# A change to a kernel

A Trainium2 kernel in raw Bass. Each change is traced through the code before it is run; then its result is given, and at the end why.

## The inputs

From the reference program:

~~~python
kernel_name = 'mk_gnn_ffn_d1_gnn_r8_d28e84'
~~~

The reference program's inputs, by name, type and shape:

~~~text
x: float32 [12500, 256]
src: int32 [200000]
dst: int32 [200000]
edge_weight: float32 [200000]
L0_gnn_bn_gamma: float32 [256]
L0_gnn_bn_beta: float32 [256]
L0_gnn_W: float32 [1024, 256]
L0_gnn_b: float32 [1024]
L0_ffn_Wr: float32 [256, 8]
L0_ffn_br: float32 [8]
L0_ffn_W1: float32 [8, 256, 256]
L0_ffn_b1: float32 [8, 256]
L0_ffn_g1: float32 [8, 256]
L0_ffn_be1: float32 [8, 256]
L0_ffn_m1: float32 [8, 256]
L0_ffn_v1: float32 [8, 256]
L0_ffn_W2: float32 [8, 256, 256]
L0_ffn_b2: float32 [8, 256]
L0_ffn_g2: float32 [8, 256]
L0_ffn_be2: float32 [8, 256]
L0_ffn_m2: float32 [8, 256]
L0_ffn_v2: float32 [8, 256]
L0_ffn_Wo: float32 [8, 256, 256]
L0_ffn_bo: float32 [8, 256]
~~~

## The kernel

This version passes the check below. Parts that the changes do not touch are left out, as marked.

~~~python
from contextlib import ExitStack
import concourse.bass as bass
from concourse import mybir
F32 = mybir.dt.float32
F32R = mybir.dt.float32r
I32 = mybir.dt.int32
U16 = mybir.dt.uint16
ALU = mybir.AluOpType
ACT = mybir.ActivationFunctionType
AX = mybir.AxisListType.X
P = 128
D = 256
KD = D // P
GROUP = 512
TG = GROUP // P
# ... lines 16 to 18 left out
NACC = 4
UN = 8
HALF = 4
WIN = 64
PAIR = 2
# ... lines 24 to 29 stand in the diff
def in_turns(eng, n, bufs, *ops):
    assert n % bufs == 1
    most = max(lag for lag, _ in ops)
    def one(j, buf):
        for lag, op in ops:
            back, b = (buf - lag) // bufs, (buf - lag) % bufs
            g = bufs * (j + back) + b
            if not isinstance(j, int) or 0 <= g < n:
                op(j + back, b, g)
    first = 1 - (-most // bufs)
    for g in range(bufs * first):
        one(g // bufs, g % bufs)
    with eng.Fori(first, n // bufs) as j:
        for buf in range(bufs):
            one(j, buf)
    for g in range(n - 1, n + most):
        one(g // bufs, g % bufs)
def fixed(eng, value):
    return value if isinstance(value, int) else eng.snap(value)
def alone(eng, passed):
    eng.sem_inc(passed, 1)
class Stage:
# ... lines 52 to 63 left out
    def sb(self, name, shape, dt=F32):
        return self.ctx.enter_context(self.nc.sbuf_tensor(name, shape, dt))
    def ps(self, name, shape):
        return self.ctx.enter_context(self.nc.psum_tensor(name, shape, F32))
    def sem(self, name):
        self.semaphores.append(self.nc.alloc_semaphore(name=name))
        return self.semaphores[-1]
    def sems(self, name, n):
        return [self.sem(f"{name}{i}") for i in range(n)]
def setup_programs(nc, T, S):
    wl = S.sb("w_rows", [P, T.OC, D])
    ones = S.sb("ones_sq", [P, P])
    ps = S.ps("ps_w", [P, 2, GROUP])
    vectors_loaded, w_loaded, zeroed, ones_set, consts, ident_ready, zero_stored, turned, copied = [
        S.sem(n) for n in ("vectors_loaded", "w_loaded", "zeroed", "ones_set", "consts", "ident_ready",
                           "zero_stored", "turned", "copied")]
    def sync(sp):
        sp.dma_start(wl[:, :, :], T.W.rearrange("(o p) d -> p o d", p=P)).then_inc(w_loaded, 16)
        with nc.allow_non_contiguous_dma(reason="two vectors of 256 as columns"):
            sp.dma_start(T.gam[:, :], T.gamma.rearrange("(k p) -> p k", p=P)).then_inc(vectors_loaded, 16)
            sp.dma_start(T.bet[:, :], T.beta.rearrange("(k p) -> p k", p=P)).then_inc(vectors_loaded, 16)
# ... lines 85 to 91 stand in the diff
    def gpsimd(pool):
        pool.memset(ones[:, :], 1.0).then_inc(ones_set, 1)
        pool.memset(T.zeros[:, :], 0.0).then_inc(zeroed, 1)
        pool.wait_ge(ones_set, 1)
# ... lines 96 to 107 stand in the diff
            .then_inc(consts, 1)
        pool.iota(T.unrank[:, :].bitcast(I32), [[0, 1]], base=(127 - 63) << 23, channel_multiplier=1 << 23) \
# ... lines 110 to 116 stand in the diff
        for o in range(T.OC):
            if o >= 2:
                pe.wait_ge(copied, o - 1)
            for k in range(KD):
                last = pe.transpose(ps[:, o % 2, k * P:(k + 1) * P], wl[:, o, k * P:(k + 1) * P],
                                    T.ident[:, :])
# ... lines 123 to 129 stand in the diff
                     ps[:, o % 2, 0:D].rearrange("p (k n) -> p k n", k=KD)).then_inc(copied, 1)
    return sync, gpsimd, tensor, scalar, consts
def edge_programs(nc, T, S):
    B = T.EDGE_BLOCKS
    L = PAIR * P
# ... lines 135 to 137 left out
    assert full == B - 1 and 0 < rest < L and whole < P - 1 and T.N + P < 1 << 15
# ... lines 139 to 141 left out
    row16 = S.sb("edge_rows16", [P, B, PAIR, 2, P], U16)
    least, base = S.sb("edge_least", [P, B]), S.sb("edge_base", [P, B])
# ... lines 144 to 147 left out
    ps_small = S.ps("ps_small", [P, GROUP])
    (padded, src_loaded, dst_loaded, w_loaded, filled, step, turned, copied, base_ready, base_stored, base_loaded,
     small, row16_ready, rows_stored) = [
        S.sem("e_" + n) for n in ("padded", "src_loaded", "dst_loaded", "w_loaded", "filled", "step", "turned",
# ... lines 152 to 169 left out
    def sync(sp):
        sp.wait_ge(row16_ready, 2)
        sp.dma_start(T.rows16.rearrange("(b c s) f e -> c b (s f e)", c=P, s=PAIR),
                     row16[:, :, :, :, :].rearrange("p b s f e -> p b (s f e)")).then_inc(rows_stored, 16)
# ... lines 174 to 178 left out
        sp.wait_ge(rows_stored, 16)
    def vector(dve):
        dve.memset(srci[:, full, :], T.N).then_inc(padded, 1)
# ... lines 182 to 185 left out
        dve.tensor_scalar(fields[:, DST], dsti[:, :, :], BANDS * T.N - 1, None, ALU.min).then_inc(step, 1)
        dve.wait_ge(src_loaded, 48)
        dve.tensor_scalar(fields[:, SRC], srci[:, :, :], T.N, None, ALU.min).then_inc(step, 1)
# ... lines 189 to 191 left out
        dve.tensor_scalar(base[:, :], least[:, :], BANDS * T.N - WIN, None, ALU.min).then_inc(step, 1)
        dve.wait_ge(step, 4)
        dve.tensor_tensor(rel[:, :, :], fields[:, DST],
                          base[:, :].rearrange("p (b a) -> p b a", a=1).to_broadcast([P, B, L]),
                          ALU.subtract).then_inc(step, 1)
# ... lines 197 to 206 left out
        dve.tensor_scalar(T.flags[:, 0:1], flag_f[:, 0:1], T.N, None, ALU.is_ge).then_inc(step, 1)
        dve.tensor_scalar(T.flags[:, 1:2], flag_f[:, 1:2], WIN, None, ALU.is_ge).then_inc(step, 1)
        dve.wait_ge(step, 9)
    def gpsimd(pool):
# ... lines 211 to 213 left out
        pool.tensor_scalar(row16[:, :, :, 1, :], rel[:, :, :].rearrange("p b (s e) -> p b s e", s=PAIR),
                           float(WIN), None, ALU.min).then_inc(row16_ready, 1)
    def tensor(pe):
        pe.wait_ge(filled, 2)
        pe.wait_ge(w_loaded, 48)
        pe.transpose(ps_small[0:B, 0:P], base[:, :], T.ident[:, :]).then_inc(small, 1)
# ... lines 220 to 241 left out
def vector_programs(nc, T, S, consts, consts_set):
# ... lines 243 to 249 left out
    wr_hi, wr_lo, v_loaded, step, std_ready, turned, wr_loaded, bias_loaded = [
        S.sem(n) for n in ("wr_hi", "wr_lo", "vec_loaded", "vec_step", "vec_std", "vec_turned", "wr_loaded",
# ... lines 252 to 262 left out
    def vector(dve):
        dve.wait_ge(wr_hi, 1)
        dve.tensor_tensor(T.wr[:, :, 1, :], wr[:, :, :], T.wr[:, :, 0, :].bitcast(F32), ALU.subtract).then_inc(wr_lo, 1)
# ... lines 266 to 271 left out
        for i in range(2):
            dve.tensor_tensor(sh[:, i, :], v[:, 5 * i, :], v[:, 5 * i + 3, :], ALU.subtract).then_inc(step, 1)
# ... lines 274 to 283 left out
    def scalar(act):
        act.wait_ge(wr_loaded, 16)
        act.copy(T.wr[:, :, 0, :], wr[:, :, :]).then_inc(wr_hi, 1)
        act.wait_ge(v_loaded, 160)
        act.wait_ge(consts, consts_set)
# ... lines 289 to 291 left out
    def tensor(pe):
        pe.wait_ge(step, 9)
        for i in range(2):
            pe.transpose(ps[:, 2 * i, :], sc[:, i, :], T.ident[0:R, 0:R])
            last = pe.transpose(ps[:, 2 * i + 1, :], sh[:, i, :], T.ident[0:R, 0:R])
        last.then_inc(turned, 1)
    return sync, finish, tensor, scalar, vector
def stage_setup(nc, T):
# ... lines 300 to 314 stand in the diff
                edge_gpsimd(pool)
            @block.tensor
            def _(pe):
                setup_tensor(pe)
                edge_tensor(pe)
                vector_tensor(pe)
            @block.scalar
            def _(act):
                setup_scalar(act)
                edge_scalar(act)
                vector_scalar(act)
            @block.vector
            def _(dve):
                edge_vector(dve)
                vector_vector(dve)
def zero_rows(sp, T, acc, row, done):
    sp.dma_start(acc[bass.ds(row, GROUP), :].rearrange("(p t) d -> p (t d)", t=TG), T.zeros[:, :]).then_inc(done, 16)
def stage_norm(nc, T):
    NB = 4
    with Stage(nc) as S:
        xin = S.sb("ln_x", [P, NB, TG, D])
        xl = S.sb("ln_y", [P, NB, TG, D])
        stats = S.sb("ln_stats", [P, NB, TG, 6])
        mv = S.sb("ln_mv", [P, NB, TG, 2])
        std = S.sb("ln_std", [P, NB, TG, 1])
        rstd = S.sb("ln_rstd", [P, NB, TG, 1])
        ps = S.ps("ps_ln", [P, NB * KD, GROUP])
        col_stats = S.sb("bn_stats", [P, KD, T.NG, 6])
# ... lines 343 to 347 left out
        zero_stored, passed, sp_passed = [S.sem(n) for n in ("n_zero_stored", "n_passed", "n_sp_passed")]
        step, col_std_ready = S.sem("bn_step"), S.sem("bn_std_ready")
        with nc.Block() as block:
            @block.sync
            def _(sp):
                def load(j, buf, g):
                    nt, np = T.tiles(g)
                    row = fixed(sp, T.first_row(g))
                    zero_row = 0 if isinstance(g, int) and g == 0 else row + GROUP
                    wait_turns(sp, y_ready[buf], j)
# ... lines 358 to 367 stand in the diff
                    nt, np = T.tiles(g)
                    pool.wait_ge(x_ready[buf], 16 * (j + 1))
                    pool.dma_start(T.group_rows(T.acc[0], T.first_row(g), g), xin[0:np, buf, 0:nt, :]) \
                        .then_inc(x_copied[buf], 16)
                in_turns(pool, T.NG, NB, (0, copy_x))
                for buf in range(NB):
                    pool.wait_ge(x_copied[buf], 16 * (T.NG // NB + (buf == 0)))
            @block.vector
            def _(dve):
                def measure(j, buf, g):
                    nt, np = T.tiles(g)
# ... lines 379 to 420 left out
                dve.tensor_tensor(T.bn_shift[:, :], T.bet[:, :], tmp[:, :, 0], ALU.subtract).then_inc(step, 1)
# ... lines 422 to 426 left out
            def _(pe):
                def turn(j, buf, g):
                    nt, np = T.tiles(g)
                    pe.wait_ge(y_ready[buf], j + 1)
                    wait_turns(pe, bank_copied[buf], KD * j)
                    for k in range(KD):
                        for t in range(nt):
                            last = pe.transpose(ps[:, KD * buf + k, t * np:(t + 1) * np],
                                                xl[0:np, buf, t, k * P:(k + 1) * P], T.ident[0:np, 0:np])
                        last.then_inc(turned[buf], 1)
                in_turns(pe, T.NG, NB, (0, turn))
            @block.scalar
            def _(act):
                def root(j, buf, g):
                    nt, np = T.tiles(g)
                    act.wait_ge(var_ready[buf], j + 1)
                    act.activation(std[0:np, buf, 0:nt, :], mv[0:np, buf, 0:nt, 1:2], ACT.Sqrt,
                                   bias=T.eps_ln[0:np, :]).then_inc(std_ready[buf], 1)
                def copy_out(j, buf, g):
                    nt, np = T.tiles(g)
                    for k in range(KD):
                        act.wait_ge(turned[buf], KD * j + k + 1)
                        act.copy(T.xt[:, k, bass.ds(T.first_row(g), nt * np)].rearrange("f (p t) -> f t p", t=nt),
                                 ps[:, KD * buf + k, 0:nt * np].rearrange("f (t p) -> f t p", t=nt)) \
                            .then_inc(bank_copied[buf], 1)
                in_turns(act, T.NG, NB, (0, root), (1, copy_out))
                act.wait_ge(step, 2)
                act.activation(col_std[:, :, :], col_mv[:, :, 1:2], ACT.Sqrt, bias=T.eps_ln[:, :]).then_inc(col_std_ready, 1)
def stage_table(nc, T, extra):
    tag = "x_" if extra else ""
    per = [T.NG // 2 + 1, T.NG // 2]
    with Stage(nc) as S:
        pos = S.sb(tag + "elu_pos", [P, 2, KD, GROUP])
# ... lines 460 to 470 stand in the diff
                run(0, (0, 0))
                return
            flag = eng.value_load(T.flags[0:1, 0:1], min_val=0, max_val=1)
            with eng.If(flag):
                for band in range(1, BANDS):
                    run(band, [(band - 1) * per[0], (band - 1) * per[1]])
        with nc.Block() as block:
            @block.scalar
            def _(act):
                def run(band, before):
                    def exponential(j, par, g):
                        turn = before[par] + j
                        nt, np = T.tiles(g)
                        w = nt * np
                        cols = bass.ds(T.first_row(g), w)
                        wait_turns(act, elu_ready[par], turn)
                        for k in range(KD):
                            last = act.activation(neg[:, par, k, 0:w], T.xt[:, k, cols], ACT.Relu,
                                                  bias=T.bn_neg[:, KD + k:KD + k + 1], scale=T.bn_neg[:, k:k + 1])
                        last.then_inc(neg_ready[par], 1)
# ... lines 491 to 503 stand in the diff
                def run(band, before):
                    def combine(j, par, g):
                        turn = before[par] + j
                        nt, np = T.tiles(g)
                        w = nt * np
                        cols = bass.ds(T.first_row(g), w)
                        wait_turns(dve, elu_ready[par], turn)
                        for k in range(KD):
                            last = dve.tensor_scalar(pos[:, par, k, 0:w], T.xt[:, k, cols], T.bn_scale[:, k:k + 1],
                                                     T.bn_shift[:, k:k + 1], ALU.mult, ALU.add)
                        last.then_inc(pos_step[par], 1)
                        dve.wait_ge(pos_step[par], 2 * turn + 1)
                        dve.tensor_scalar(pos[:, par, :, 0:w], pos[:, par, :, 0:w], 0.0, -1.0, ALU.max, ALU.add) \
                            .then_inc(pos_step[par], 1)
                        dve.wait_ge(pos_step[par], 2 * turn + 2)
                        dve.wait_ge(exp_ready[par], turn + 1)
                        wait_turns(dve, products[par], 2 * turn)
                        dve.tensor_tensor(xe[:, par, :, 0:w], neg[:, par, :, 0:w], pos[:, par, :, 0:w], ALU.add) \
                            .then_inc(elu_ready[par], 1)
                    def add_bias(j, par, g):
                        turn = before[par] + j
# ... lines 525 to 531 stand in the diff
                            dve.tensor_tensor(rows[0:np, par, tiles, :],
                                              ps[0:np, 2 * par + i, 0:nt // 2 * D].rearrange("p (t d) -> p t d", d=D),
# ... lines 534 to 551 stand in the diff
                    def multiply(j, par, g):
                        turn = before[par] + j
                        nt, np = T.tiles(g)
                        pe.wait_ge(elu_ready[par], turn + 1)
                        wait_turns(pe, bank_read[par], 2 * turn)
                        for i in range(2):
                            for n in range(nt // 2):
                                t = i * nt // 2 + n
                                for k in range(KD):
                                    last = pe.matmul(ps[0:np, 2 * par + i, n * D:(n + 1) * D],
                                                     xe[:, par, k, t * np:(t + 1) * np],
                                                     T.wt[:, k, band * D:(band + 1) * D],
                                                     start=(k == 0), stop=(k == KD - 1))
                            last.then_inc(products[par], 1)
                    in_turns(pe, T.NG, 2, (0, multiply))
                bands(pe, run)
            @block.sync
            def _(sp):
                def run(band, before):
                    def store(j, par, g):
                        turn = before[par] + j
                        nt, np = T.tiles(g)
                        row = T.first_row(g)
                        zero_row = 0 if isinstance(g, int) and g == 0 else row + GROUP
# ... lines 576 to 584 stand in the diff
                        sp.wait_ge(stored[par], 16 * (before[par] + per[par]))
                bands(sp, run)
                if not extra:
                    sp.wait_ge(zero_stored, 16 * T.NG)
def stage_messages(nc, T):
    ROUNDS = T.CHUNKS // UN
    NH = UN // HALF
    NB = 4
    PIECE, RAWS = 4, 4
    SPLIT_FROM = 5
    C = D + 2
    with Stage(nc) as S:
# ... lines 597 to 605 stand in the diff
        later = S.sb("later", [P, NH, HALF])
        own = S.sb("own_target", [P, NH, HALF])
        away = S.sb("away", [P, NH, HALF])
        target = S.sb("target_row", [P, NH, HALF], I32)
        rowi = S.sb("table_row_i", [P, NH, HALF], I32)
        ps_rows = S.ps("ps_rows", [P, NB, GROUP])
        ps_sum = S.ps("ps_sum", [P, NB, GROUP])
        ranked, zero_col = S.sem("ranked"), S.sem("zero_col")
# ... lines 614 to 617 left out
        rows_ready, spread_ready, same_ready, rows_out, hi_ready, sum_ready, added = [
            S.sems(n, UN) for n in ("rows_ready", "spread_ready", "same_ready", "rows_out", "hi_ready",
                                    "sum_ready", "added")]
        passed = S.sem("m_passed")
        raw_piece = S.sb("raw_piece", [P, RAWS, PIECE, D])
        piece_loaded, piece_hi, piece_split = S.sems("piece_loaded", RAWS), S.sem("piece_hi"), S.sem("piece_split")
        def run(windows):
            def slots():
                return [(u, u // HALF, u % HALF, u % NB, u // NB) for u in range(UN)]
# ... lines 627 to 651 left out
            def sync(sp):
# ... lines 653 to 660 left out
                def load(r, u, h, i, bank, n):
                    if i == 0:
                        chunk = r * UN + h * HALF
                        if not isinstance(chunk, int):
                            chunk = sp.snap(chunk)
                        wait_turns(sp, same_ready[HALF * h + HALF - 1], r)
                        sp.dma_start(row16[:, h, :, :, :].rearrange("p c f e -> p (c f e)"),
                                     T.rows16[bass.ds(chunk, HALF), :, :].rearrange("(a c) f e -> a (c f e)", a=1)
                                     .to_broadcast([P, HALF * 2 * P])).then_inc(row16_loaded[h], 16)
                    if windows and i % PAIR == 0:
                        w = u // PAIR
# ... lines 672 to 680 stand in the diff
                    if i:
                        return
                    wait_turns(act, rows_read[NB - 1], PB * r + h - 1)
                    act.copy(edge[:, h, :, :], T.edges[:, NH * r + h, :, :]).then_inc(edge_ready[h], 1)
                def weight_rows(r, u, h, i, bank, n):
# ... lines 686 to 689 left out
                    act.activation(w_hi[:, u, 0:D], ps_rows[:, bank, 0:D], ACT.Copy, scale=edge[:, h, WGT, i:i + 1]) \
                        .then_inc(hi_ready[u], 1)
                def sum_out(r, u, h, i, bank, n):
                    act.wait_ge(sum_ready[u], r + 1)
                    wait_turns(act, added[u], 16 * r)
                    act.copy(sums[:, u, 0:D + 1], ps_sum[:, bank, 0:D + 1]).then_inc(sum_copied[bank], 1)
                def piece_high(c):
                    n = piece_of(c, SPLIT_FROM)
                    if n is not None:
                        act.wait_ge(piece_loaded[n % RAWS], 16 * (n // RAWS + 1))
                        act.copy(pieces[n][1][0], raw_piece[:, n % RAWS, :, :]).then_inc(piece_hi, 1)
                rounds(act, (0, fetch), (1, weight_rows), (6, sum_out), beside=piece_high)
            def tensor(pe):
                def bring_rows(r, u, h, i, bank, n):
                    wait_turns(pe, rows_read[bank], PB * r + n)
                    if windows:
                        pe.wait_ge(spread_ready[u], r + 1)
                        if i % PAIR == 0:
                            pe.wait_ge(rows_ready[u], 16 * (r + 1))
                        mm = pe.matmul(ps_rows[:, bank, 0:D], spread[:, u, :], win[:, u // PAIR, :],
# ... lines 710 to 718 stand in the diff
                    pe.wait_ge(same_ready[u], r + 1)
                    pe.wait_ge(rows_read[bank], PB * r + n + 1)
                    pe.matmul(ps_sum[:, bank, 0:C], same[:, u, :], w_hi[:, u, :], start=True, stop=False)
                    pe.matmul(ps_sum[:, bank, 0:C], same[:, u, :], w_lo[:, u, :], start=False, stop=True) \
                        .then_inc(sum_ready[u], 1)
# ... lines 724 to 726 left out
            def vector(dve):
                def compare(r, u, h, i, bank, n):
                    if i == 0:
                        dve.wait_ge(edge_ready[h], r + 1)
                        dve.wait_ge(row16_loaded[h], 16 * (r + 1))
                        if not windows:
                            for k in range(HALF):
                                wait_turns(dve, rows_ready[HALF * h + k], 16 * r)
# ... lines 735 to 741 stand in the diff
                                      ALU.is_equal).then_inc(same_ready[u], 1)
                def keep(r, u, h, i, bank, n):
                    if i == 0:
                        wait_turns(dve, target_ready[h], r)
                        dve.tensor_copy(own[:, h, :], edge[:, h, SRC, :]).then_inc(own_ready[h], 1)
                        dve.tensor_tensor(away[:, h, :], T.spare[:, :], edge[:, h, SRC, :], ALU.subtract) \
                            .then_inc(away_ready[h], 1)
                def weight_low(r, u, h, i, bank, n):
                    dve.wait_ge(hi_ready[u], r + 1)
                    dve.scalar_tensor_tensor(out=w_lo[:, u, 0:D], in0=ps_rows[:, bank, 0:D],
                                             scalar=edge[:, h, WGT, i:i + 1], in1=w_hi[:, u, 0:D].bitcast(F32),
                                             op0=ALU.mult, op1=ALU.subtract).then_inc(rows_read[bank], 1)
                def targets(r, u, h, i, bank, n):
                    if i < HALF - 1:
                        return
                    for _, hh, _, b, m in slots():
                        if hh == h:
                            dve.wait_ge(sum_copied[b], PB * r + m + 1)
                    ranks = sums[:, HALF * h:HALF * (h + 1), D]
# ... lines 761 to 767 left out
                    for k in range(HALF):
                        wait_turns(dve, added[HALF * h + k], 16 * r)
                    dve.tensor_tensor(target[:, h, :], away[:, h, :], own[:, h, :], ALU.add) \
                        .then_inc(target_ready[h], 1)
                def piece_low(c):
                    n = piece_of(c, SPLIT_FROM)
                    if n is not None:
                        hi, lo = pieces[n][1]
                        dve.wait_ge(piece_hi, n + 1)
                        dve.tensor_tensor(lo, raw_piece[:, n % RAWS, :, :], hi.bitcast(F32), ALU.subtract) \
                            .then_inc(piece_split, 1)
                rounds(dve, (0, compare), (7, targets), (3, keep), (3, weight_low), beside=piece_low)
            def gpsimd(pool):
                def gather(r, u, h, i, bank, n):
                    if i == 0:
# ... lines 783 to 789 stand in the diff
                    if i == 0:
                        pool.wait_ge(target_ready[h], r + 1)
                    if u < NACC:
                        wait_turns(pool, added[u + NACC], 16 * r)
# ... lines 794 to 796 left out
                    pool.indirect_dma_start(T.acc[u % NACC], bass.IndirectOffsetOnAxis(ap=target[:, h, i:i + 1], axis=0),
# ... lines 798 to 800 left out
                else:
                    rounds(pool, (0, gather), (UN, add))
                for u in range(UN):
                    pool.wait_ge(added[u], 16 * ROUNDS)
            return sync, scalar, tensor, vector, gpsimd
        one_by_one = run(False)
        by_window = run(True)
# ... lines 808 to 813 left out
        with nc.Block() as block:
            @block.sync
            def _(sp):
                either(sp, 0)
            @block.scalar
            def _(act):
                act.copy(w_hi[:, :, D:D + 1], T.rank[:, :].rearrange("p (a b) -> p a b", a=1).to_broadcast([P, UN, 1])) \
                    .then_inc(ranked, 1)
                either(act, 1)
            @block.tensor
            def _(pe):
                either(pe, 2)
            @block.vector
            def _(dve):
                zero = T.zeros[:, 0:2 * UN].rearrange("p (u c) -> p u c", u=UN)
                dve.tensor_copy(w_hi[:, :, D + 1:C], zero[:, :, 0:1])
                dve.tensor_copy(w_lo[:, :, D:C], zero).then_inc(zero_col, 1)
                either(dve, 3)
            @block.gpsimd
            def _(pool):
                either(pool, 4)
def stage_mixture(nc, T):
# ... lines 836 to 838 left out
    with Stage(nc) as S:
# ... lines 840 to 858 left out
        x_loaded, y_ready, stored = [S.sems(n, 2) for n in ("mx_loaded", "my_ready", "m_stored")]
# ... lines 860 to 862 left out
        passed = S.sem("mix_passed")
        (stats_done, var_ready, std_ready, rstd_ready, xl_ready, tr_ready, tr_hi, tr_read, lg_ready, gate_step, exp_ready,
         gate_ready, gate_turned, gate_t_ready, bo_ready, bo_added, l2_done, l3_done) = [
            S.sem("m_" + n) for n in ("stats_done", "var_ready", "std_ready", "rstd_ready", "xl_ready", "tr_ready",
# ... lines 867 to 878 left out
        assert [u[0] for s in range(STEPS) for u in units(s)] == list(range(PER))
# ... lines 880 to 897 left out
        with nc.Block() as block:
            @block.sync
            def _(sp):
                def load(j, par, g):
                    nt, np = T.tiles(g)
                    row = fixed(sp, T.first_row(g))
                    wait_turns(sp, stored[par], 16 * j)
                    sp.dma_start(y[0:np, par, 0:nt, :], T.group_rows(T.acc[0], row, g)).then_inc(x_loaded[par], 16)
                    for k in range(NACC - 1):
                        wait_turns(sp, part_added[k], g)
                        sp.dma_start(part[0:np, k, 0:nt, :], T.group_rows(T.acc[k + 1], row, g)) \
                            .then_inc(part_loaded[k], 16)
                def store(j, par, g):
                    nt, np = T.tiles(g)
                    row = fixed(sp, T.first_row(g))
                    for i in range(2):
                        sp.wait_ge(o_added[i], EX * (g + 1))
                    sp.dma_start(T.group_rows(T.out, row, g), y[0:np, par, 0:nt, :]).then_inc(stored[par], 16)
                load(0, 0, 0)
                load(0, 1, 1)
                for par in range(2):
                    store(0, par, par)
                    load(1, par, par + 2)
                with sp.Fori(1, T.NG // 2 - 1) as j:
                    for par in range(2):
                        store(j, par, 2 * j + par)
                        load(j + 1, par, 2 * j + par + 2)
                n = T.NG // 2 - 1
                store(n, 0, 2 * n)
                load(n + 1, 0, 2 * n + 2)
                store(n, 1, 2 * n + 1)
                store(n + 1, 0, 2 * n + 2)
                sp.wait_ge(stored[1], 16 * (n + 1))
                sp.wait_ge(stored[0], 16 * (n + 2))
            @block.gpsimd
            def _(pool):
                def add_parts(j, par, g):
                    nt, np = T.tiles(g)
                    pool.wait_ge(x_loaded[par], 16 * (j + 1))
                    for k in range(NACC - 1):
                        pool.wait_ge(part_loaded[k], 16 * (g + 1))
                        if k:
                            pool.wait_ge(part_added[k - 1], g + 1)
                        pool.tensor_tensor(y[0:np, par, 0:nt, :], y[0:np, par, 0:nt, :], part[0:np, k, 0:nt, :], ALU.add) \
                            .then_inc(part_added[k], 1)
                in_turns(pool, T.NG, 2, (0, add_parts))
            @block.tensor
            def _(pe):
# ... lines 946 to 986 left out
                def step(s, j, par, g):
# ... lines 988 to 1006 left out
                    if s >= 2:
# ... lines 1008 to 1011 left out
                        for i in range(2):
                            wait_turns(pe, o_added[i], EX * g + e)
                            for n in range(nt // 2):
                                t = i * nt // 2 + n
                                rows = slice(t * np, (t + 1) * np)
# ... lines 1017 to 1022 left out
            def _(act):
                def prepare(k, j, par, g):
# ... lines 1025 to 1030 left out
                    if k in (4, 5):
                        act.wait_ge(tr_ready, 2 * g + (k - 4) + 1)
                        act.copy(xhi[:, par, k - 4, 0:w], tr[:, 0:w]).then_inc(tr_hi, 1)
                    if k == 7:
                        act.wait_ge(gate_step, 4 * g + 4)
                        act.activation(lg[0:np, 0:nt, :], lg[0:np, 0:nt, :], ACT.Exp).then_inc(exp_ready, 1)
# ... lines 1037 to 1070 left out
            def _(dve):
                def prepare(k, j, par, g):
                    nt, np = T.tiles(g)
                    w = nt * np
                    tiles = slice(0, nt)
                    def wide(a):
                        return a.to_broadcast([np, nt, EX])
                    if k == 3:
# ... lines 1079 to 1089 left out
                        dve.reciprocal(rstd[0:np, tiles, :], std[0:np, tiles, :]).then_inc(rstd_ready, 1)
# ... lines 1091 to 1096 left out
                    if k in (4, 5):
                        dve.wait_ge(tr_hi, 2 * g + (k - 4) + 1)
                        dve.tensor_tensor(xlo[:, par, k - 4, 0:w], tr[:, 0:w], xhi[:, par, k - 4, 0:w].bitcast(F32),
                                          ALU.subtract).then_inc(tr_read, 1)
                    if k == 6:
# ... lines 1102 to 1110 left out
                        dve.tensor_reduce(red[0:np, 0, tiles, :], logits, AX, ALU.max).then_inc(gate_step, 1)
# ... lines 1112 to 1114 left out
                    if k == 7:
                        dve.wait_ge(exp_ready, 3 * g + 1)
                        dve.tensor_reduce(red[0:np, 1, tiles, :], lg[0:np, tiles, :], AX, ALU.add).then_inc(exp_ready, 1)
                        dve.wait_ge(exp_ready, 3 * g + 2)
                        dve.reciprocal(red[0:np, 2, tiles, :], red[0:np, 1, tiles, :]).then_inc(exp_ready, 1)
                        dve.wait_ge(exp_ready, 3 * g + 3)
# ... lines 1121 to 1157 left out
def gnn_and_mixture(nc, a, out):
    T = Tensors()
    T.x, T.src, T.dst, T.ew, T.gamma, T.beta, T.W, T.b = [a[n] for n in INPUTS[:8]]
    T.Wr, T.br, T.W1, T.W2, T.Wo, T.bo = [a["L0_ffn_" + n] for n in ("Wr", "br", "W1", "W2", "Wo", "bo")]
    T.vec_inputs = [a["L0_ffn_" + n] for n in ("b1", "g1", "be1", "m1", "v1", "b2", "g2", "be2", "m2", "v2")]
    T.out = out
    T.N, T.E, T.EX = T.x.shape[0], T.src.shape[0], T.Wr.shape[1]
    T.OC = T.W.shape[0] // P
    T.NG = (T.N + GROUP - 1) // GROUP
    assert T.NG % 2 == 1 and T.x.shape[1] == D and T.W.shape[0] == BANDS * D
    T.REST = T.N - (T.NG - 1) * GROUP
    assert T.REST % 2 == 0 and T.REST <= 2 * P
    T.first_row = lambda g: T.N - T.REST if isinstance(g, int) and g == 0 else (g - 1) * GROUP
    T.tiles = lambda g: (2, T.REST // 2) if isinstance(g, int) and g == 0 else (TG, P)
    def group_rows(a, row, g):
        nt, np = T.tiles(g)
        return a[bass.ds(row, nt * np), :].rearrange("(p t) d -> p t d", t=nt)
    T.group_rows = group_rows
# ... lines 1176 to 1189 stand in the diff
        T.base_row = K.sb("base_row", [1, T.EDGE_BLOCKS * P], I32)
        T.flags = K.sb("flags", [1, 2], I32)
        T.edges = K.sb("edges", [P, T.EDGE_BLOCKS * P * PAIR // HALF, FIELDS, HALF])
        T.wr = K.sb("wr_parts", [P, KD, 2, T.EX], F32R)
        T.br_bc, T.bo_sb = K.sb("br_bc", [P, T.EX]), K.sb("bo_sb", [T.EX, D])
        T.vec_cols = K.sb("vec_cols", [P, 4, T.EX * KD])
        with Stage(nc) as G:
            T.gam, T.bet = G.sb("gamma", [P, KD]), G.sb("beta", [P, KD])
            T.bn_scale, T.bn_shift, T.bn_neg = G.sb("bn_scale", [P, KD]), G.sb("bn_shift", [P, KD]), G.sb("bn_neg", [P, 2 * KD])
            T.bias_bc = G.sb("bias_bc", [P, BANDS * D])
            T.wt = G.sb("w_turned", [P, KD, BANDS * D])
            stage_setup(nc, T)
            T.xt = G.sb("xt", [P, KD, T.N])
# ... lines 1203 to 1205 left out
        T.w1, T.w2, T.wo = [[K.sb(f"{n}_{h}", [P, KD, T.EX, D], F32R) for h in ("hi", "lo")] for n in ("w1", "w2", "wo")]
# ... lines 1207 to 1223 left out
~~~

## The check

Each version is built for the chip and then run in the instruction-level simulator with its race detector on. The run must end, and the outputs must be finite and agree with the reference within bounds. A version can fail by a data race, a semaphore race, a deadlock, NaN or inf, wrong values, a read of memory that it has not written, or a refusal by the build. The simulator fills memory that was never written with NaN and refuses most reads of bytes that still belong to an earlier tile.

## Change 1, to the kernel above

~~~diff
--- before.py
+++ after.py
@@ -24,6 +24,7 @@
 BANDS = 4
 SRC, WGT, DST = range(3)
 FIELDS = 3
+EARLY = 8
 def wait_turns(eng, sem, n):
     if not isinstance(n, int) or n > 0:
         eng.wait_ge(sem, n)
@@ -85,7 +86,7 @@
         sp.dma_start(T.bias_bc[:, :], T.b.rearrange("(a n) -> a n", a=1).to_broadcast([P, BANDS * D])) \
             .then_inc(vectors_loaded, 16)
         sp.wait_ge(zeroed, 1)
-        sp.dma_start(T.table[T.N:T.N + WIN, :], T.zeros[0:WIN, 0:2 * D]).then_inc(zero_stored, 16)
+        sp.dma_start(T.table[T.N:T.N + WIN, :], T.zeros[0:WIN, 0:D]).then_inc(zero_stored, 16)
         sp.dma_start(T.acc[0][T.N:T.N + P, :], T.zeros[:, 0:D]).then_inc(zero_stored, 16)
         sp.wait_ge(vectors_loaded, 48)
         sp.wait_ge(zero_stored, 32)
@@ -96,12 +97,8 @@
         pool.affine_select(out=T.ident[:, :], in_=ones[:, :], compare_op=ALU.is_equal, fill=0.0, base=0,
                            pattern=[[-1, P]], channel_multiplier=1).then_inc(ident_ready, 1)
         pool.wait_ge(ident_ready, 1)
-        for i in range(2):
-            if i:
-                pool.wait_ge(consts, i)
-            pool.iota(T.win_row[i * WIN:(i + 1) * WIN, :], [[0, 1]], base=0, channel_multiplier=1,
-                      allow_small_or_imprecise_dtypes=True).then_inc(consts, 1)
-        pool.wait_ge(consts, 2)
+        pool.iota(T.win_row[:, :], [[0, 1]], base=0, channel_multiplier=1,
+                  allow_small_or_imprecise_dtypes=True).then_inc(consts, 1)
         pool.iota(T.spare[:, :], [[0, HALF]], base=T.N, channel_multiplier=1,
                   allow_small_or_imprecise_dtypes=True).then_inc(consts, 1)
         pool.iota(T.rank[:, :].bitcast(I32), [[0, 1]], base=(127 + 63) << 23, channel_multiplier=-(1 << 23)) \
@@ -110,7 +107,7 @@
             .then_inc(consts, 1)
         pool.memset(T.eps_ln[:, :], LN_EPS).then_inc(consts, 1)
         pool.memset(T.eps_ffn[:, :], FFN_EPS).then_inc(consts, 1)
-        pool.wait_ge(consts, 7)
+        pool.wait_ge(consts, 6)
     def tensor(pe):
         pe.wait_ge(ident_ready, 1)
         pe.wait_ge(w_loaded, 16)
@@ -123,7 +120,6 @@
             last.then_inc(turned, 1)
     def scalar(act):
         act.wait_ge(ident_ready, 1)
-        act.copy(T.ident_r[:, :], T.ident[:, :])
         for o in range(T.OC):
             act.wait_ge(turned, o + 1)
             act.copy(T.wt[:, :, o * P:(o + 1) * P],
@@ -300,15 +296,19 @@
     with Stage(nc) as S:
         setup_sync, setup_gpsimd, setup_tensor, setup_scalar, consts = setup_programs(nc, T, S)
         edge_loads, edge_sync, edge_gpsimd, edge_tensor, edge_scalar, edge_vector = edge_programs(nc, T, S)
-        vector_loads, vector_finish, vector_tensor, vector_scalar, vector_vector = vector_programs(nc, T, S, consts, 7)
+        vector_loads, vector_finish, vector_tensor, vector_scalar, vector_vector = vector_programs(nc, T, S, consts, 6)
+        early_stored = S.sem("early_zero_stored")
         with nc.Block() as block:
             @block.sync
             def _(sp):
                 edge_loads(sp)
                 setup_sync(sp)
                 vector_loads(sp)
+                for n in range(EARLY):
+                    zero_rows(sp, T, T.acc[3], n * GROUP, early_stored)
                 edge_sync(sp)
                 vector_finish(sp)
+                sp.wait_ge(early_stored, 16 * EARLY)
             @block.gpsimd
             def _(pool):
                 setup_gpsimd(pool)
@@ -358,10 +358,11 @@
                     alone(sp, sp_passed)
                     wait_turns(sp, x_copied[buf], 16 * j)
                     sp.dma_start(xin[0:np, buf, 0:nt, :], T.group_rows(T.x, row, g)).then_inc(x_ready[buf], 16)
-                    for acc in (T.acc[1], T.acc[3]):
-                        zero_rows(sp, T, acc, zero_row, zero_stored)
+                    zero_rows(sp, T, T.acc[1], zero_row, zero_stored)
+                    if not (isinstance(g, int) and g < EARLY):
+                        zero_rows(sp, T, T.acc[3], zero_row, zero_stored)
                 in_turns(sp, T.NG, NB, (0, load))
-                sp.wait_ge(zero_stored, 16 * 2 * T.NG)
+                sp.wait_ge(zero_stored, 16 * (2 * T.NG - EARLY))
             @block.gpsimd
             def _(pool):
                 def copy_x(j, buf, g):
@@ -460,11 +461,10 @@
         neg = S.sb(tag + "elu_neg", [P, 2, KD, GROUP])
         xe = S.sb(tag + "elu", [P, 2, KD, GROUP])
         rows = S.sb(tag + "table_rows", [P, 2, TG, D])
-        parts = S.sb(tag + "table_parts", [P, 2, TG, 2, D], F32R)
         ps = S.ps(tag + "ps_table", [P, 4, GROUP])
-        neg_ready, pos_step, exp_ready, elu_ready, products, bank_read, rows_hi, rows_lo, stored = [
+        neg_ready, pos_step, exp_ready, elu_ready, products, bank_read, stored = [
             S.sems(tag + n, 2) for n in ("neg_ready", "pos_step", "exp_ready", "elu_ready", "products", "bank_read",
-                                         "rows_hi", "rows_lo", "rows_stored")]
+                                         "rows_stored")]
         zero_stored = S.sem(tag + "t_zero_stored")
         def bands(eng, run):
             if not extra:
@@ -491,13 +491,7 @@
                         act.wait_ge(neg_ready[par], turn + 1)
                         act.activation(neg[:, par, :, 0:w], neg[:, par, :, 0:w], ACT.Exp, scale=-1.0) \
                             .then_inc(exp_ready[par], 1)
-                    def rows_high(j, par, g):
-                        turn = before[par] + j
-                        nt, np = T.tiles(g)
-                        act.wait_ge(bank_read[par], 2 * (turn + 1))
-                        wait_turns(act, stored[par], 16 * turn)
-                        act.copy(parts[0:np, par, 0:nt, 0, :], rows[0:np, par, 0:nt, :]).then_inc(rows_hi[par], 1)
-                    in_turns(act, T.NG, 2, (0, exponential), (2, rows_high))
+                    in_turns(act, T.NG, 2, (0, exponential))
                 bands(act, run)
             @block.vector
             def _(dve):
@@ -525,7 +519,7 @@
                         nt, np = T.tiles(g)
                         bias = T.bias_bc[0:np, band * D:(band + 1) * D].rearrange("p (a d) -> p a d", a=1) \
                             .to_broadcast([np, nt // 2, D])
-                        wait_turns(dve, rows_lo[par], turn)
+                        wait_turns(dve, stored[par], 16 * turn)
                         for i in range(2):
                             tiles = slice(i * nt // 2, (i + 1) * nt // 2)
                             dve.wait_ge(products[par], 2 * turn + i + 1)
@@ -534,18 +528,6 @@
                                               bias, ALU.add).then_inc(bank_read[par], 1)
                     in_turns(dve, T.NG, 2, (0, combine), (1, add_bias))
                 bands(dve, run)
-            @block.gpsimd
-            def _(pool):
-                def run(band, before):
-                    def rows_low(j, par, g):
-                        turn = before[par] + j
-                        nt, np = T.tiles(g)
-                        pool.wait_ge(rows_hi[par], turn + 1)
-                        pool.tensor_tensor(parts[0:np, par, 0:nt, 1, :], rows[0:np, par, 0:nt, :],
-                                           parts[0:np, par, 0:nt, 0, :].bitcast(F32), ALU.subtract) \
-                            .then_inc(rows_lo[par], 1)
-                    in_turns(pool, T.NG, 2, (0, rows_low))
-                bands(pool, run)
             @block.tensor
             def _(pe):
                 def run(band, before):
@@ -576,9 +558,9 @@
                         row = fixed(sp, band * T.N + row)
                         if not extra:
                             zero_rows(sp, T, T.acc[2], fixed(sp, zero_row), zero_stored)
-                        sp.wait_ge(rows_lo[par], turn + 1)
+                        sp.wait_ge(bank_read[par], 2 * (turn + 1))
                         sp.dma_start(T.table[bass.ds(row, nt * np), :].rearrange("(t p) d -> p t d", p=np),
-                                     parts[0:np, par, 0:nt, :, :].rearrange("p t h d -> p t (h d)").bitcast(F32)) \
+                                     rows[0:np, par, 0:nt, :]) \
                             .then_inc(stored[par], 16)
                     in_turns(sp, T.NG, 2, (0, store))
                     for par in range(2):
@@ -597,9 +579,9 @@
         edge = S.sb("edge_cols", [P, NH, FIELDS, HALF])
         row16 = S.sb("edge_row16", [P, NH, HALF, 2, P], U16)
         same = S.sb("same_target", [P, UN, P], F32R)
-        spread = S.sb("spread", [P, UN, P], F32R)
-        win = S.sb("window", [P, UN // PAIR, D], F32R)
-        gathered = S.sb("gathered", [P, UN, 2, D], F32R)
+        spread = S.sb("spread", [WIN, UN, P])
+        win = S.sb("window", [WIN, UN // PAIR, D])
+        gathered = S.sb("gathered", [P, UN, D])
         w_hi = S.sb("weighted_hi", [P, UN, C], F32R)
         w_lo = S.sb("weighted_lo", [P, UN, C], F32R)
         sums = S.sb("chunk_sums", [P, UN, C])
@@ -672,9 +654,7 @@
                         row = sp.value_load(T.base_row[0:1, bass.ds(r * (UN // PAIR) + w, 1)], min_val=0,
                                             max_val=BANDS * T.N - WIN)
                         wait_turns(sp, rows_out[u + PAIR - 1], r)
-                        sp.dma_start(win[:, w, :].bitcast(F32),
-                                     T.table[bass.ds(row, WIN), :].rearrange("r (k d) -> k r d", k=2)) \
-                            .then_inc(rows_ready[u], 16)
+                        sp.dma_start(win[:, w, :], T.table[bass.ds(row, WIN), :]).then_inc(rows_ready[u], 16)
                 rounds(sp, (0, load), beside=load_piece)
             def scalar(act):
                 def fetch(r, u, h, i, bank, n):
@@ -710,9 +690,7 @@
                                        start=True, stop=True)
                     else:
                         pe.wait_ge(rows_ready[u], 16 * (r + 1))
-                        pe.matmul(ps_rows[:, bank, 0:D], T.ident_r[:, :], gathered[:, u, 0, :], start=True, stop=False)
-                        mm = pe.matmul(ps_rows[:, bank, 0:D], T.ident_r[:, :], gathered[:, u, 1, :],
-                                       start=False, stop=True)
+                        mm = pe.matmul(ps_rows[:, bank, 0:D], T.ident[:, :], gathered[:, u, :], start=True, stop=True)
                     mm.then_inc(rows_out[u], 1)
                 def sum_rows(r, u, h, i, bank, n):
                     wait_turns(pe, sum_copied[bank], PB * r + n)
@@ -735,7 +713,7 @@
                             dve.tensor_copy(rowi[:, h, :], edge[:, h, DST, :]).then_inc(rowi_ready[h], 1)
                     if windows:
                         wait_turns(dve, rows_out[u], r)
-                        dve.tensor_scalar(spread[:, u, :], row16[:, h, i, 1, :], T.win_row[:, :], None, ALU.is_equal) \
+                        dve.tensor_scalar(spread[:, u, :], row16[0:WIN, h, i, 1, :], T.win_row[:, :], None, ALU.is_equal) \
                             .then_inc(spread_ready[u], 1)
                     wait_turns(dve, sum_ready[u], r)
                     dve.tensor_scalar(same[:, u, :], row16[:, h, i, 0, :], edge[:, h, SRC, i:i + 1], None,
@@ -783,7 +761,7 @@
                         pool.wait_ge(rowi_ready[h], r + 1)
                     wait_turns(pool, rows_out[u], r)
                     alone(pool, passed)
-                    pool.indirect_dma_start(gathered[:, u, :, :].rearrange("p h d -> p (h d)").bitcast(F32), None, T.table,
+                    pool.indirect_dma_start(gathered[:, u, :], None, T.table,
                                             bass.IndirectOffsetOnAxis(ap=rowi[:, h, i:i + 1], axis=0)) \
                         .then_inc(rows_ready[u], 16)
                 def add(r, u, h, i, bank, n):
@@ -1176,14 +1154,14 @@
     T.CHUNKS = -(-T.E // (P * UN)) * UN
     T.EDGE_BLOCKS = -(-T.CHUNKS // (P * PAIR))
     T.ACC_ROWS = T.NG * GROUP
-    assert T.ACC_ROWS >= T.N + P and 2 * WIN == P
-    T.table = nc.dram_tensor("node_table", [BANDS * T.N, 2 * D], F32, kind="Internal").ap()
+    assert T.ACC_ROWS >= T.N + P
+    T.table = nc.dram_tensor("node_table", [BANDS * T.N, D], F32, kind="Internal").ap()
     T.acc = [nc.dram_tensor(f"message_sum{i}", [T.ACC_ROWS, D], F32, kind="Internal").ap() for i in range(NACC)]
     T.rows16 = nc.dram_tensor("edge_rows", [T.EDGE_BLOCKS * P * PAIR, 2, P], U16, kind="Internal").ap()
     T.base_dram = nc.dram_tensor("window_rows", [T.EDGE_BLOCKS * P], I32, kind="Internal").ap()
     with Stage(nc) as K:
-        T.ident, T.ident_r = K.sb("ident", [P, P]), K.sb("ident_r", [P, P], F32R)
-        T.win_row, T.spare = K.sb("win_row", [2 * WIN, 1]), K.sb("spare_row", [P, HALF])
+        T.ident = K.sb("ident", [P, P])
+        T.win_row, T.spare = K.sb("win_row", [WIN, 1]), K.sb("spare_row", [P, HALF])
         T.rank, T.unrank = K.sb("rank", [P, 1]), K.sb("unrank", [P, 1])
         T.zeros = K.sb("zeros", [P, TG * D])
         T.eps_ln, T.eps_ffn = K.sb("eps_ln", [P, 1]), K.sb("eps_ffn", [P, 1])
~~~

### Trace

1. The hunks, in order.
 - `EARLY = 8` is new.
 - The pad store to `T.table` reads D columns of `T.zeros` instead of 2·D.
 - `win_row` is written by one iota over [WIN, 1]; the `consts` total goes from 7 to 6.
 - The copy into `ident_r` goes.
 - stage_setup gains eight `zero_rows` on `T.acc[3]`, the semaphore `early_stored`, and a wait for 16·8.
 - stage_norm skips some `T.acc[3]` zeroing; the final `zero_stored` wait becomes 16·(2·NG − 8).
 - stage_table drops `parts`, `rows_hi`, `rows_lo`, `rows_high` and the gpsimd program; `add_bias` waits on `stored`, `store` waits on `bank_read` and reads `rows`.
 - stage_messages: `spread` and `win` become fp32 on WIN partitions, `gathered` becomes [P, UN, D], and the window DMA, the gather matmul, the compare and the indirect gather follow.
 - The table becomes [BANDS·N, D]; `ident_r` is dropped and `win_row` shrinks.

2. Pad store. `T.table[T.N:T.N + WIN, :]` is now 64 × 256 and `T.zeros[0:WIN, 0:D]` is 64 × 256. `sp.wait_ge(zeroed, 1)` stands before it. Shapes and order agree.

3. Constants. The `consts` increments are win_row 1, spare 2, rank 3, unrank 4, eps_ln 5, eps_ffn 6. The pool waits for 6 and `vector_programs` is given 6. Both waits are for the complete total, so no subset of increments can meet them. Of the removed internal waits, one separated the two writes of the two halves of `win_row` and the other separated the second half's write from the write of `spare`; there is one write of `win_row` now, and it starts at partition 0, as the write of `spare` does. `ident_ready` waits by the PE and ACT do not depend on the removed copy. All printed uses of `ident_r` are gone.

4. Early zeroing. `zero_rows(sp, T, T.acc[3], n * GROUP, early_stored)` for n = 0..7 writes rows 0..4095. Is `T.zeros` filled by then? `setup_sync` ran first on the same engine, with `wait_ge(zeroed, 1)`. Setup's other printed accumulator write is on `T.acc[0]`. The wait for 128 equals 8 × 16, the full total. Inside stage_setup this is ordered.

5. stage_norm: which groups skip? `zero_row` is 0 for g = 0 and `row + GROUP` = g·512 otherwise, so group g zeroes rows g·512 to g·512+511, matching early block n = g. The skip is `if not (isinstance(g, int) and g < EARLY)`. When is g an int? `in_turns(sp, T.NG, NB, (0, load))` has bufs = 4 and most = 0, so `first = 1 - (-0 // 4)` = 1.
 - Prologue `range(bufs * first)`: g = 0, 1, 2, 3 with Python ints. All four skip.
 - `eng.Fori(first, n // bufs)`: j runs 1 to NG//4 − 1 as a loop value; the `isinstance(j, int)` test in `one` and `fixed`'s `snap` show it is not an int. Then g = 4·j + buf is not an int, and the skip never applies. The trip j = 1 covers g = 4, 5, 6, 7 and zeroes `T.acc[3]` again for each.
 - Epilogue: g = NG − 1, an int. With eight early blocks inside `ACC_ROWS` and NG % 4 = 1, NG is at least 9, so g ≥ 8 and it does not skip.

6. Count. `T.acc[1]` gives NG stores. `T.acc[3]` gives NG − 4. The semaphore reaches 16·(2·NG − 4). The wait is `sp.wait_ge(zero_stored, 16 * (2 * T.NG - EARLY))` = 16·(2·NG − 8). For NG = 13 the stores number 4 + 16 + 2 = 22, total 352, while the wait is for 288. Four whole stores may be outstanding when it passes.

7. Does an earlier wait close it? Within `load`, SP waits on `y_ready`, on `x_copied` and on the `sp_passed` pairing, none of which covers the last zero stores. Issue order on the SP queue gives no completion order: the Trainium skill's page on DMA bandwidth and descriptors says that completion is not FIFO per issuing engine and that, with two DMAs sharing a semaphore, a count can be filled by the increments of a later one. So the wait for 288 can be met by different sets of increments out of 352. Other printed waits, such as the pool's on `x_copied`, concern other DMAs. The last zero stores are also unordered with the end of the stage and whatever then reuses the semaphore; the Stage lines that deal with `S.semaphores` are left out.

8. Data consequence. Rows 2048..4095 of `T.acc[3]` are zeroed twice, but the first time is complete by the `early_stored` wait, so values are unaffected. The final four stores, among them `T.acc[1]` and `T.acc[3]` of the last group, could still be in flight when stage_messages accumulates into them. That access lies later, beyond stage_table.

9. stage_table. Does `store` see complete `rows`? `bank_read[par]` is incremented twice per turn, once after each half, so `2 * (turn + 1)` is the full count: turn 0 waits for 2, turn 1 for 4. Does `add_bias` overwrite rows being stored? It waits for `stored[par]` at 16·turn, one store per turn, complete. The removed ACT wait on `bank_read` guarded only the removed copy from `rows` into `parts`. The output DMA takes `(t p) d -> p t d`, [np, nt, D], against `rows[0:np, par, 0:nt, :]`; shapes agree. It closes.

10. stage_messages. The windows matmul takes `spread[:, u, :]` with K = 64 and `win[:, u // PAIR, :]` as 64 × 256, both fp32 from partition 0, output 128 × 256 in one bank. `spread` is written by the compare of `row16[0:WIN, ...]` with the 64 × 1 `win_row`; formerly the two 64-row halves of `win` held hi and lo parts, now one holds fp32. `rows_ready` and `rows_out` counts are unchanged. The gather matmul, with `start=True, stop=True` on `ident` and `gathered[:, u, :]`, replaces two accumulating ones; the indirect gather moves D columns from a table D wide. These close. SBUF use falls.

11. Weighing. The fp32 rewrite holds up. The skip test removes four stores while the wait's constant removes eight, independent of schedule. The first fault met is at the end of stage_norm: a `zero_stored` wait for less than the issued total, which different DMA increments can satisfy. A data race on the accumulators would come later. The version is forecast to fail with a semaphore race.

Verdict before the run: it fails with a semaphore race (chance of passing: 4 in 100).

### Result

The version failed with a semaphore race.

~~~text
SemaphoreRace: SP (I-1225) waits for semaphore $136 n_zero_stored >= 672, which can be met by SP (I-413) (incremented it to 624), SP (I-414) (incremented it to 640), SP (I-433) (incremented it to 656), SP (I-434) (incremented it to 672) and also by SP (I-453) (incremented it to 688), SP (I-454) (incremented it to 704), SP (I-461) (incremented it to 720), SP (I-462) (incremented it to 736): on hardware the wait may pass after either.
~~~

## Trying a fix

Steps 5 and 6 found it: `zero_stored` is the message's `n_zero_stored`. With NG = 25, the wait is 16·42 = 672, but 46 stores reach 736. Groups 4 to 7 need integer `g`, so that the skip removes all eight; lowering `EARLY` would shrink the early zeroing.

~~~diff
--- before.py
+++ after.py
@@ -362,5 +362,5 @@
                     if not (isinstance(g, int) and g < EARLY):
                         zero_rows(sp, T, T.acc[3], zero_row, zero_stored)
-                in_turns(sp, T.NG, NB, (0, load))
+                in_turns(sp, T.NG, NB, (0, load), (EARLY - NB, lambda j, buf, g: None))
                 sp.wait_ge(zero_stored, 16 * (2 * T.NG - EARLY))
             @block.gpsimd
~~~

An empty operation at lag 4 makes `most` 4 and `first` 2, so groups 0 to 7 are unrolled and skip. The loop covers 8 to 23; group 24 is in the epilogue, where `load` is bounded by `g < n`. Stores are 25 + 17 = 42, exactly 672. Turn counts and order stay. The risk is a second fault hidden in the fp32 table or message stages, whose left-out lines may matter. Chance of passing: 86 in 100.

The patched version passed the check.

The run confirms that the semaphore race is gone and that the fp32 table rewrite passes with it; the patched version was not run on a chip. The patch cures the fault: the wait again asks for all that is issued, and all eight early blocks are skipped. It adds no wait. It gives up only compactness, since four more groups of `load` are unrolled. The hunks of the change were not tested one by one.

## Why change 1 failed

A wait on a shared count is safe when each increment that it does not count is ordered after the wait, or after the increments that it does count. The four surplus stores are issued before the wait and ordered after neither. The DMA page of the Trainium skill supports this: DMAs sharing a semaphore can fill one another's count. Before the change every group zeroed both accumulators, and `16 * 2 * T.NG` was the full total.

On a chip the wait could pass early. Whether that harms is unsettled. Later SP stores in stage_table, fully awaited, likely land after the zero stores, since the page says a semaphore increment lands after that SDMA engine's earlier writes. Whether the semaphore is reused while increments are pending lies in omitted lines.

The trace in hindsight. Steps 5 and 6 decided it, and their NG = 13 example, 352 against 288, is sound arithmetic; the run shows the same gap of four stores.

Step 8's "could still be in flight when stage_messages accumulates into them" is likely too strong: SP waits in stage_table for stores issued later, as told above. No run reported the race on the accumulators that step 11 expects later. Step 7's remark on the end of the stage rests on omitted Stage lines. Step 7 is also wrong that SP waits on "the `sp_passed` pairing" within `load`: the printed `alone` only increments that semaphore, and the printed `load` has no wait on it; the conclusion does not depend on this.

The patched version keeps the table and fp32 changes closed in steps 9 and 10, and the early zeroing of eight blocks.

To carry over. When a Python-level test such as `isinstance(g, int)` skips DMAs in a partly unrolled loop, count the trips where it can be true and compare the stores issued with the constant in the final wait.
